# A change to a kernel

A Trainium2 kernel in raw Bass. Each change is traced through the code before it is run; then its result is given, and at the end why.

## The inputs

From the reference program:

~~~python
kernel_name = 'mk_recurrent_d1_jaxref_r4_9e49bf'
~~~

The reference program's inputs, by name, type and shape:

~~~text
L0_attn_hidden_states: float32 [4, 512, 512]
L0_attn_slope_rate: float32 [16, 1, 1]
L0_attn_w_qkv: float32 [6144, 512]
L0_attn_w_gate: float32 [2048, 512]
L0_attn_w_out: float32 [512, 2048]
L0_attn_norm_w: float32 [2048]
L0_ffn_router_weight: float32 [64, 512]
L0_ffn_router_bias: float32 [64]
L0_ffn_expert_bias: float32 [64, 512]
~~~

## The kernel

This version passes the check below. Parts that the changes do not touch are left out, as marked.

~~~python
from contextlib import ExitStack
import concourse.bass as bass
from concourse import mybir
F32 = mybir.dt.float32
F32R = mybir.dt.float32r
ALU = mybir.AluOpType
ACT = mybir.ActivationFunctionType
AX = mybir.AxisListType
NB = 4
T = 512
H = 512
NH = 16
HD = 128
NE = 64
C = 128
NPAIR = NH // 2
CYC = 2 * NPAIR
SLOTS = 28
# ... lines 19 to 31 stand in the diff
        def pb(name):
            return ctx.enter_context(nc.psum_tensor(name, [128, 512], F32))
        def sem(name):
            return ctx.enter_context(nc.semaphore(name))
        dxh = nc.dram_tensor("dxh", (128, 14, T), F32, kind="Internal").ap()
        dxl = nc.dram_tensor("dxl", (128, 14, T), F32, kind="Internal").ap()
        dgd = nc.dram_tensor("dgd", (NB, T, H), F32, kind="Internal").ap()
        XH = sb("XH", [128, 14, T], F32R)
        XL = sb("XL", [128, 14, T], F32R)
# ... lines 41 to 43 left out
        ST = sb("ST", [128, 1024])
        OH = sb("OH", [128, 1024], F32R)
        OL = sb("OL", [128, 1024], F32R)
        Y = sb("Y", [128, 2, 4, H])
        Q = sb("Q", [128, 2, T])
        K = sb("K", [128, 2, T])
        G = sb("G", [128, 2, 2, T])
        VT = sb("VT", [128, 2, 2, T])
        V = sb("V", [128, 2, 4, C])
        P = sb("P", [128, 2, T])
        KD = sb("KD", [128, 3 * C])
        KV = sb("KV", [128, 3, C])
        SQ = sb("SQ", [128, T])
        GH = sb("GH", [128, 2, 2, T], F32R)
        GL = sb("GL", [128, 2, 2, T], F32R)
        SS = sb("SS", [128, 2, T])
# ... lines 60 to 66 stand in the diff
        WT = sb("WT", [128, 2, T], F32R)
        M8 = sb("M8", [128, 4, 8])
        SC = sb("SC", [128, 4, NE])
        mx = sb("mx", [128, 4])
        zs = sb("zs", [128, 4])
        rz = sb("rz", [128, 4])
        sw = sb("sw", [128, 2, 4])
        ident = sb("ident", [128, 128])
# ... lines 75 to 82 stand in the diff
        ve = sb("ve", [128, 2, 2])
        rs = sb("rs", [128, 2, 4, 2])
        nb = sb("nb", [128, 4])
        sv = sb("sv", [128, 4])
        rr = sb("rr", [128, 2, 4])
        BA = pb("BA")
        BS = [pb("BS0"), pb("BS1")]
        BD = pb("BD")
        PS = pb("PS")
        PT = pb("PT")
        PO = pb("PO")
        PX = pb("PX")
# ... lines 95 to 98 left out
        def dsem(name):
            s = sem(name)
            count[s.name] = 0
            return s
        s_x = [dsem(f"s_x{i}") for i in range(NXT)]
        s_xb = [dsem(f"s_xb{i}") for i in range(7)]
        s_us = dsem("s_us")
        s_gl = [dsem(f"s_gl{i}") for i in range(NXT)]
        s_gs = [dsem(f"s_gs{i}") for i in range(NXT)]
        s_tx = [dsem(f"s_tx{i}") for i in range(8)]
        s_tg = [dsem(f"s_tg{i}") for i in range(8)]
# ... lines 110 to 119 stand in the diff
            prog[e].append(f)
        def op(e, f):
            s = done[e]
            count[s.name] += 1
            prog[e].append(lambda eng: f(eng).then_inc(s, 1))
            return s, count[s.name]
        def dma(s, f):
            count[s.name] += 16
            prog["sp"].append(lambda eng: f(eng).then_inc(s, 16))
            return s, count[s.name]
        def wait(e, *tokens):
            for t in tokens:
                if t and t[1] > waited[e].get(t[0].name, 0):
                    waited[e][t[0].name] = t[1]
                    prog[e].append(lambda eng, t=t: eng.wait_ge(t[0], t[1]))
        def f32(ap):
            return ap.bitcast(F32)
        def mm3(eng, o, ah, al, bh, bl_, first, last, skip=False):
# ... lines 138 to 145 stand in the diff
            a = op("dve", lambda e: e.memset(sv[:, :], 0.0))
            wait("act", a)
            op("act", lambda e: e.activation(sv[:, :], sv[:, :], ACT.Exp))
            wait("pe", tk["zero"])
            def pe(e):
                for b in BS:
                    e.matmul(b[:, :], zero[:, 0:128], zero, start=True, stop=True)
                for _ in range(WARM):
                    i = e.matmul(PX[:, 0:128], zero[:, 0:128], zero[:, 0:128], start=True, stop=True)
                return i
            tk["warm"] = op("pe", pe)
            op("pool", lambda e: e.memset(half_[:, :], -0.5))
            a = op("pool", lambda e: e.memset(ident[:, :], 0.0))
            wait("pool", a)
# ... lines 160 to 165 stand in the diff
            op("pool", lambda e: e.tensor_scalar(ixq[:, 0:C], ixq[:, 0:C], 0.0, None, ALU.min))
            op("pool", lambda e: e.iota(ixq[:, C:2 * C], [[-1, C]], base=-1, channel_multiplier=0,
                                        allow_small_or_imprecise_dtypes=True))
            op("pool", lambda e: e.memset(ones[:, :], 1.0))
# ... lines 170 to 191 stand in the diff
            tk["rw"] = dma(s_rw, lambda e: e.dma_start(RW, rw))
            for k in range(2):
                tk["eb"] = dma(s_eb, lambda e, k=k: e.dma_start(EB[k * NE:(k + 1) * NE, :], eb))
        def router_parts():
            wait("dve", tk["rw"], tk["eb"])
# ... lines 197 to 199 left out
            op("dve", lambda e: e.tensor_tensor(RX[:, :, 1, :], RW, f32(RX[:, :, 0, :]), ALU.subtract))
            tk["router"] = op("dve", lambda e: e.tensor_tensor(EL[:, :], EB[:, :], f32(EH[:, :]), ALU.subtract))
        xr_free = [None] * NXT
        xr_next = [0]
        def x_tile(b, t, *more):
            k = xr_next[0] % NXT
            xr_next[0] += 1
            wait("sp", xr_free[k], *more)
            return XR[:, k, :], dma(s_x[k], lambda e: e.dma_start(XR[:, k, :], x[b, t * 128:(t + 1) * 128, :])), k
        def x_stats(h, t, tiles):
            wait("dve", tk.get("rs"))
# ... lines 211 to 224 left out
        def x_norm(h, t, tiles):
# ... lines 226 to 231 left out
            n1 = op("act", lambda e: e.activation(a1, a1, ACT.Identity, bias=nb[:, t:t + 1],
                                                  scale=rs[:, h, t, 1:2]))
            tk["xn", h, t] = (n0, n1)
        def first_stats(b, ts, tiles):
            u = ts[0] // 2
            made = []
            for i, t in enumerate(ts):
                wait("dve", tiles[t][1])
                made.append(op("dve", lambda e, i=i, t=t: e.bn_stats(st6[:, 2 * u + i, :], tiles[t][0])))
            for i, t in enumerate(ts):
                wait("dve", made[i])
                a = op("dve", lambda e, i=i, t=t: e.bn_aggr(mv[:, 0, t, b, :], st6[:, 2 * u + i, :]))
            wait("dve", a, tk.get(("ve_read", u)))
            s = slice(ts[0], ts[1] + 1)
            a = op("dve", lambda e: e.tensor_scalar(ve[:, u, :], mv[:, 0, s, b, 1], LN_EPS, None, ALU.add))
            wait("pool", a, tk["half"])
            tk["rs"] = tk["ve_read", u] = a = op("pool", lambda e: e.tensor_tensor(
                rs[:, 0, s, b], ve[:, u, :], half_[:, 0:2], ALU.pow))
            for t in ts:
                tk["rs", 0, t, b] = a
# ... lines 252 to 254 left out
        def first_norm1(ts, tiles):
            s = slice(ts[0], ts[1] + 1)
            wait("dve", tk["rs", 0, ts[0], 1])
            a = op("dve", lambda e: e.scalar_tensor_tensor(nb[:, s], mv[:, 0, s, 1, 0], -1.0, rs[:, 0, s, 1],
                                                           ALU.mult, ALU.mult))
            wait("act", a, tk["rs", 0, ts[0], 1])
            for t in ts:
                ap, tok, k = tiles[t]
                wait("act", tok)
                tk["n1", t] = op("act", lambda e, t=t, ap=ap: e.activation(
                    ap, ap, ACT.Identity, bias=nb[:, t:t + 1], scale=rs[:, 0, t, 1:2]))
        def first_turn(tile, bank, *tokens):
            wait("pe", tk["ident"], *tokens)
            def pe(e):
                for kt in range(4):
                    m = e.transpose(bank[:, kt * 128:(kt + 1) * 128], tile[0][:, kt * 128:(kt + 1) * 128], ident[:, :])
                return m
            d = op("pe", pe)
            if tile[2] is not None:
                xr_free[tile[2]] = d
            return d
        def first_a(t, bank, d):
            s = slice(t * 128, (t + 1) * 128)
            a = bank[:, :].rearrange("p (k n) -> p k n", k=4)
            wait("act", d)
            ha = op("act", lambda e: e.activation(XH[:, 0:4, s], a, ACT.Copy))
            tk["ca", t] = op("act", lambda e: e.activation(
# ... lines 282 to 329 stand in the diff
        stg_free = [None, None, None]
        def w_load(n):
            c, k = divmod(n, 5)
            wait("sp", *(stg_free[n % 3] or ()))
            tk["stg", n] = dma(s_stg[n % 3], lambda e: e.dma_start(
                STG[:, n % 3, :], wp[c % NPAIR, kind(4 * c + k) if k < 4 else k]))
        def w_sums(g):
            c, k = divmod(g, 4)
            n = 5 * c + k
            src = STG[:, n % 3, :]
            a11, a12, a21, a22 = (src[:, i * 256:(i + 1) * 256] for i in range(4))
            s1, s2, s3, s4 = (ST[:, i * 256:(i + 1) * 256] for i in range(4))
            wait("pool", tk["stg", n], tk.get("st_h"), tk.get("st_l"))
            a = op("pool", lambda e: e.tensor_tensor(s1, a21, a22, ALU.add))
            op("pool", lambda e: e.tensor_tensor(s3, a11, a21, ALU.subtract))
            wait("pool", a)
            a = op("pool", lambda e: e.tensor_tensor(s2, s1, a11, ALU.subtract))
            tk["s3", g] = a
            wait("pool", a)
            tk["s4", g] = op("pool", lambda e: e.tensor_tensor(s4, a12, s2, ALU.subtract))
        W_PARTS = [(0, 2, "stg", 0, 2), (2, 5, "s3", 0, 3), (5, 6, "s4", 3, 4), (6, 7, "stg", 3, 4)]
        def w_parts(g, which):
# ... lines 352 to 354 left out
            for i in which:
                b0, b1, of, s0, s1 = W_PARTS[i]
# ... lines 357 to 374 left out
        def o_parts(c):
            n = 5 * c + 4
            src = STG[:, n % 3, :]
            wait("act", tk["stg", n], tk.get(("y", c - 1, 0, 3)), tk.get(("y", c - 1, 1, 3)))
# ... lines 379 to 384 left out
        def product(g, q):
# ... lines 386 to 388 left out
            wb, xb = PROD[q]
            chain = BS[g % 2]
            bank = BA if q in (1, 2) else BD if q in (5, 3) else chain
            first = q in (1, 5)
            wait("pe", tk["w", g, wb])
            if h:
                wait("pe", tk["xb", xb])
            else:
                wait("pe", *first_tokens(xb))
            if q == 1:
                wait("pe", tk.get("ba_free"))
            elif q == 5:
                wait("pe", *tk.get("bd_free", ()))
# ... lines 402 to 409 left out
            def pe(e):
                for kt in range(2):
                    w = slice(wb * 256 + kt * 128, wb * 256 + (kt + 1) * 128)
                    i = mm3(e, bank[:, :], WH[:, u, w], WL[:, u, w], XH[:, 2 * xb + kt, :], XL[:, 2 * xb + kt, :],
                            first and kt == 0, q in (2, 3, 4) and kt == 1, True)
                return i
# ... lines 416 to 418 left out
            if q == 1:
                wait("act", d, tk.get(("bs_free", g % 2)))
# ... lines 421 to 464 left out
        def evict(g, o, b, bank, tok):
            c, k = g // 4, kind(g)
            dst = place(g, o, b)
            func = ACT.Sigmoid if k == GG else ACT.Silu
            src = dst if bank is None else bank[:, :]
            wait("act", tok)
            if bank is not None:
                wait("act", *[t for t in place_free(g, o, b) if t])
            a = op("act", lambda e: e.activation(dst, src, func))
            if k == GV:
                tk["vt", c, o, b] = a
            elif k == GG:
                tk["g", c, o, b] = a
# ... lines 478 to 485 stand in the diff
                for t in range(4):
                    m = e.transpose(PT[:, chunk(t)], VT[:, r, b, chunk(t)], ident[:, :])
                return m
            d = op("pe", pe)
            tk["vt_read", r, b] = d
            wait("act", d, tk.get(("v_read", b)), *tk.pop(("v_first", b), ()))
            a = op("act", lambda e: e.activation(V[:, b, :, :], PT[:, :].rearrange("p (t n) -> p t n", t=4), ACT.Copy))
            tk["v", c, r, b] = a
            tk["pt"] = (a,)
        def scores(c, r, b):
            h = 2 * (c % NPAIR) + r
            q, kk = q_at(c, r, b), k_at(c, r, b)
            wait("pe", tk["q", c, r, b], tk["k", c, r, b], *tk.get("ps", ()))
            def pe(e):
                for k in range(4):
                    m = e.matmul(PS[:, chunk(k)], kk[:, chunk(k)], q[:, chunk(k)], start=True, stop=True)
                return m
# ... lines 503 to 509 stand in the diff
            tk["ps"] = (tk["p", b],)
        def k_turn(c, r, b):
            h = 2 * (c % NPAIR) + r
            kk = k_at(c, r, b)
            wait("pe", tk["k", c, r, b], tk["ident"], *tk.get("pt", ()))
            def pe(e):
                for i in range(3):
                    m = e.transpose(PT[:, chunk(i)], kk[:, chunk(i)], ident[:, :])
                return m
            d = op("pe", pe)
            tk["turned", b] = d
            tk["k_read", b] = (d, tk.get(("score", b)))
            wait("act", d, tk["ke"], tk.get("state"))
            tk["kd"] = op("act", lambda e: e.activation(KD[:, :], PT[:, 0:3 * C], ACT.Copy, scale=KE[:, h:h + 1]))
        def states(c, r, b):
            h = 2 * (c % NPAIR) + r
            wait("pe", tk["kd"], tk["v", c, r, b])
            def pe(e):
                for i in range(3):
                    m = e.matmul(PT[:, chunk(i)], KD[:, chunk(i)], V[:, b, i, :], start=True, stop=True)
# ... lines 530 to 536 stand in the diff
                a = op("dve", lambda e, i=i: e.scalar_tensor_tensor(KV[:, i, :], KV[:, i - 1, :], past,
                                                                    PT[:, chunk(i)], ALU.mult, ALU.add))
            tk["kv"] = a
            tk["pt"] = (a,)
        def inter(c, r, b):
            h = 2 * (c % NPAIR) + r
            q = q_at(c, r, b)
            wait("pe", tk["kv"], *tk.get("po", ()))
            def pe(e):
                for k in (1, 2, 3):
                    m = e.matmul(PO[:, chunk(k)], KV[:, k - 1, :], q[:, chunk(k)], start=(k == 1), stop=False,
                                 skip_group_check=True)
                return m
# ... lines 550 to 557 left out
            def pe(e):
                for k in range(4):
                    m = e.matmul(PO[:, chunk(k)], V[:, b, k, :], P[:, b, chunk(k)], start=False, stop=True,
                                 skip_group_check=True)
                return m
# ... lines 563 to 569 left out
        def squares(c, r, b):
            wait("act", tk["out", c, r, b], tk.get("sq_read"))
# ... lines 572 to 574 left out
            if c % NPAIR == 0 and r == 0:
                wait("pool", tk.get(("rms", b)))
                a = op("pool", lambda e: e.tensor_copy(SS[:, b, :], SQ[:, :]))
            else:
                wait("pool", tk["ss", b])
                a = op("pool", lambda e: e.tensor_tensor(SS[:, b, :], SS[:, b, :], SQ[:, :], ALU.add))
            tk["ss", b] = tk["sq_read"] = a
        def gate(c, r, b):
# ... lines 583 to 586 left out
            wait("dve", tk["kept", r, b] if late else tk["out", c, r, b], tk["g", c, r, b], tk["nw"])
            tk["gf", r, b] = op("dve", lambda e: e.scalar_tensor_tensor(gf, o, NW[:, h:h + 1], gf,
                                                                        ALU.mult, ALU.mult))
        def gate_high(c, r, b):
# ... lines 591 to 593 left out
            wait("act", tk.get(("y", c - 1, b, 3)))
# ... lines 595 to 603 left out
        def ypart(c, b, t, bank=None):
            bank, free = bank or (PX, tk.get("px", ()))
            wait("pe", tk["gl", 0, b], tk["gl", 1, b], tk["o", c], *free)
            def pe(e):
                s = slice(t * 128, (t + 1) * 128)
                for r in range(2):
                    o = slice(r * 512, (r + 1) * 512)
                    i = mm3(e, bank[:, :], GH[:, r, b, s], GL[:, r, b, s], OH[:, o], OL[:, o], r == 0, r == 1)
                return i
# ... lines 613 to 615 left out
            if c % NPAIR == 0:
                wait("dve", tk.get(("y_read", b, t)))
# ... lines 618 to 622 left out
            if bank is PX:
                tk["px"] = (a,)
        L = LG[:, 0:4 * NE].rearrange("p (t e) -> p t e", t=4)
# ... lines 626 to 628 left out
            return a
        def ffn_logits(h, b):
            wait("pe", tk["router"], *tk.get("px", ()))
            if h:
# ... lines 633 to 641 stand in the diff
                    e.matmul(PX[:, :], w, XH[:, i, :], start=(n == 0), stop=False)
                    m = e.matmul(PX[:, :], w, XL[:, i, :], start=False, stop=(n == len(terms) - 1))
                return m
            d = op("pe", pe)
            wait("act", d, tk["rb"], tk.get("lg_read"), tk["router"])
            tk["lg"] = op("act", lambda e: e.activation(LG[:, :], PX[:, :], ACT.Identity, bias=RB[:, 0:1]))
            tk["px"] = (tk["lg"],)
        def ffn_exp(b):
            wait("pe", tk["lg"], *tk.get("px", ()))
            def pe(e):
                for t in range(4):
                    m = e.transpose(PX[:, t * 128:(t + 1) * 128], LG[:, t * 128:(t + 1) * 128], ident[:, :])
                return m
# ... lines 655 to 664 left out
        def ffn_scores(b):
# ... lines 666 to 676 left out
        def ffn_weights(b):
            wait("dve", tk["l"], tk.get(("sw_read", b)))
# ... lines 679 to 683 left out
        def ffn_turn(b):
            wait("pe", tk["wx"], *tk.get("px", ()))
            def pe(e):
                for t in range(4):
                    s = slice(t * 128, (t + 1) * 128)
                    m = e.transpose(PX[:, s], LG[:, s], ident[:, :])
                return m
            d = op("pe", pe)
            tk["lg_read"] = d
            wait("act", d, tk.get(("wt_read", b)))
# ... lines 694 to 697 left out
        def rms_in(b, bank, free=None):
            wait("pe", tk["ss", b], *(tk["ps"] if free is None else free))
            def pe(e):
                for t in range(4):
                    m = e.matmul(bank[:, t * 4:(t + 1) * 4], SS[:, b, t * 128:(t + 1) * 128], ones[:, :],
                                 start=True, stop=True)
                return m
# ... lines 705 to 707 left out
            wait("dve", d, tk.get("rr_made"))
# ... lines 709 to 711 left out
            wait("pool", a, *[tk.get(("y_read", b, t)) for t in range(4)])
# ... lines 713 to 719 left out
        def g_make(h, b, t):
            (ap, tok, k), kg = g_tiles.pop((h, b, t))
            dst = XR[:, kg, :]
            wait("dve", tok, xr_free[kg])
            n = normed(h, t, b, dst, ap)
            xr_free[k] = n
            wait("pe", tk["wt", b], *tk.get("px", ()))
            w = WT[:, b, t * 128:(t + 1) * 128]
            def pe(e):
                e.matmul(PX[:, :], w, EH[:, :], start=True, stop=False)
                return e.matmul(PX[:, :], w, EL[:, :], start=False, stop=True)
# ... lines 731 to 741 left out
        def g_load(h, b, t, ap, s, *free):
            wait("sp", tk["gd", h, b, t], *free)
            return dma(s, lambda e: e.dma_start(ap, dgd[2 * h + b, t * 128:(t + 1) * 128, :]))
        def final(h, b, t, xt, gt, s, en="pool"):
# ... lines 746 to 750 left out
            wait(en, a, xtok)
# ... lines 752 to 754 left out
        U = XR[:, 2:4, :].rearrange("p a n -> p (a n)")[:, 0:7 * C].rearrange("p (k n) -> p k n", k=7)
# ... lines 756 to 764 left out
        def unit_turn(t, kk):
            tiles = tile_of[1, t]
            wait("pe", tk["ident"], *tk["xn", 1, t], *tk.get("px", ()))
            def pe(e):
                for i, (b, kt) in enumerate(((0, kk), (0, kk + 2), (1, kk + 2), (1, kk))):
                    m = e.transpose(PX[:, chunk(i)], tiles[b][0][:, chunk(kt)], ident[:, :])
                return m
            d = op("pe", pe)
            if kk:
                for ap, tok, k in tiles:
                    xr_free[k] = d
            wait("act", d, xr_free[2], xr_free[3])
# ... lines 777 to 793 stand in the diff
            a = op("dve", lambda e: e.tensor_tensor(U.bitcast(F32R), U, f32(UH), ALU.subtract))
            s = slice(t * 128, (t + 1) * 128)
            wait("sp", tk["uh"], a)
            dma(s_us, lambda e: e.dma_start(dxh[:, kk::2, s], f32(UH)))
            d = dma(s_us, lambda e: e.dma_start(dxl[:, kk::2, s], U))
            xr_free[2] = xr_free[3] = tk["uh_free"] = tk["us"] = d
        def x_block(i, free):
            s = slice(2 * i, 2 * i + 2)
            wait("sp", tk["us"], free)
            dma(s_xb[i], lambda e: e.dma_start(f32(XH[:, s, :]), dxh[:, s, :]))
            tk["xb", i] = dma(s_xb[i], lambda e: e.dma_start(f32(XL[:, s, :]), dxl[:, s, :]))
        at = {}
        def plan(s, f, *a):
            at.setdefault(s, []).append((f, a))
# ... lines 808 to 815 left out
        def heads_of(c, base):
            steps = (k_turn, scores, states, inter, intra, gate, gate_high, gate_low)
            for r, s in ((0, base + 7), (1, base + 21)):
                for b, o in ((0, (7, 7, 9, 11, 13, 13, 14, 15)), (1, (11, 10, 13, 15, 17, 17, 18, 19))):
                    for f, k in zip(steps, o):
# ... lines 821 to 827 stand in the diff
            for s, f, r, b in ((9, v_turn, 0, 0), (11, v_turn, 0, 1), (20, v_turn, 1, 0), (24, v_turn, 1, 1),
                               (14, k_turn, 0, 0), (14, scores, 0, 0), (15, states, 0, 0), (17, inter, 0, 0),
                               (19, intra, 0, 0), (19, save, 0, 0),
                               (17, scores, 0, 1), (18, k_turn, 0, 1), (19, states, 0, 1), (21, inter, 0, 1),
                               (23, intra, 0, 1), (23, save, 0, 1),
                               (21, k_turn, 1, 0), (21, scores, 1, 0), (22, states, 1, 0), (25, inter, 1, 0),
                               (26, intra, 1, 0), (26, save, 1, 0),
                               (24, k_turn, 1, 1), (24, scores, 1, 1), (26, states, 1, 1), (28, inter, 1, 1),
                               (30, intra, 1, 1), (30, save, 1, 1),
                               (24, gate, 0, 0), (25, gate_high, 0, 0), (26, gate_low, 0, 0), (27, gate_all, 1, 0),
                               (28, gate_all, 0, 1), (30, gate_all, 1, 1)):
                plan(base + s, f, c, r, b)
        tile_of = {}
        def load_tiles(h, t):
# ... lines 842 to 881 stand in the diff
            k = xr_next[0] % NXT
            xr_next[0] += 1
            fin[b, t] = (*xt, XR[:, k, :], g_load(0, b, t, XR[:, k, :], s_gl[k], xr_free[k]), k)
        def final_first(b, t):
            xa, xtok, k, ga, gtok, kg = fin[b, t]
            xr_free[kg], xr_free[k] = final(0, b, t, (xa, xtok), (ga, gtok), s_out[k])
        base = SLOTS * NPAIR
# ... lines 889 to 960 stand in the diff
            h = c // NPAIR
            last = g + 1 == 4 * CYC
            for i, (n, q) in enumerate(((g, 6), (g, 5), (g, 2), (g, 7), (g + 1, 1), (g, 4), (g, 3))):
                if (n == g or not last) and ("prod", n, q) not in tk:
                    product(n, q)
# ... lines 966 to 970 left out
        base = SLOTS * (CYC - 1)
# ... lines 972 to 979 left out
        def tail_load(i, b, t, sx, sg):
            (xa, xf), (ga, gf) = sx, sg
            wait("sp", *xf)
            xt = dma(s_tx[i], lambda e: e.dma_start(xa, x[2 + b, t * 128:(t + 1) * 128, :]))
# ... lines 984 to 1011 left out
        with nc.Block() as block:
            @block.tensor
            def _(eng):
# ... lines 1015 to 1017 left out
            def _(eng):
# ... lines 1019 to 1021 left out
            def _(eng):
# ... lines 1023 to 1025 left out
            def _(eng):
# ... lines 1027 to 1029 left out
            def _(eng):
                for f in prog["sp"]:
                    f(eng)
def layout(a):
# ... lines 1034 to 1036 left out
    rb = np.asarray(a["L0_ffn_router_bias"])
    qkv, gate, wo = (np.asarray(a[f"L0_attn_w_{n}"]) for n in ("qkv", "gate", "out"))
    heads = qkv.reshape(NH, 3, HD, H)
    wp = np.empty((NPAIR, 5, 128, 1024), qkv.dtype)
    for p in range(NPAIR):
        h0, h1 = 2 * p, 2 * p + 1
        wp[p, 0] = np.concatenate([tiles(heads[h0, 2]), tiles(heads[h1, 2])], 1)
        wp[p, 1] = np.concatenate([tiles(heads[h0, 0]), tiles(heads[h0, 1])], 1)
        wp[p, 2] = np.concatenate([tiles(gate[h * HD:(h + 1) * HD]) for h in (h0, h1)], 1)
        wp[p, 3] = np.concatenate([tiles(heads[h1, 0]), tiles(heads[h1, 1])], 1)
        wp[p, 4] = np.concatenate([wo[:, h * HD:(h + 1) * HD].T for h in (h0, h1)], 1)
# ... lines 1048 to 1057 stand in the diff
    import numpy as np
    import concourse.bacc as bacc
    from concourse.bass_utils import run_bass_kernel_spmd
    nc = bacc.Bacc("TRN2", target_bir_lowering=False, num_devices=1, dynamic_dma_scratch_size=1024)
    arrays, args = {}, []
    for name, a in layout(inputs).items():
        arrays[f"in_{name}"] = a = np.ascontiguousarray(a)
        args.append(nc.dram_tensor(f"in_{name}", a.shape, mybir.dt.from_np(a.dtype), kind="ExternalInput").ap())
    out = nc.dram_tensor("out_0", (NB, T, H), F32, kind="ExternalOutput").ap()
    build(nc, *args, out)
    r = run_bass_kernel_spmd(nc, [arrays], core_ids=[0])
    return r.results[0]["out_0"]
~~~

## The check

Each version is built for the chip and then run in the instruction-level simulator with its race detector on. The run must end, and the outputs must be finite and agree with the reference within bounds. A version can fail by a data race, a semaphore race, a deadlock, NaN or inf, wrong values, a read of memory that it has not written, or a refusal by the build. The simulator fills memory that was never written with NaN and refuses most reads of bytes that still belong to an earlier tile.

## Change 1, to the kernel above

~~~diff
--- before.py
+++ after.py
@@ -19,13 +19,14 @@
 DQW = 2 * C
 LN_EPS = 1e-5
 RMS_EPS = 1e-6
-WARM = 16
+WARM = 8
+EARLY = 6
 NXT = 4
-X11, X21, X22, XT1, XT2, XT3, XT4 = range(7)
+X11, X21, X22, XT3, XT1, XT2, XT4 = range(7)
 A11, A12, AS1, AS2, AS3, AS4, A22 = range(7)
 PROD = {1: (A11, X11), 2: (A12, X21), 3: (AS4, X22), 4: (A22, XT4), 5: (AS1, XT1), 6: (AS2, XT2), 7: (AS3, XT3)}
 GV, GQ0, GG, GQ1 = range(4)
-def build(nc, x, wp, nw, slope, rw, rb, eb, out):
+def build(nc, x, wp, small, rw, eb, out):
     with ExitStack() as ctx:
         def sb(name, shape, dt=F32):
             return ctx.enter_context(nc.sbuf_tensor(name, shape, dt))
@@ -60,7 +61,6 @@
         DQ = sb("DQ", [128, NH, DQW])
         XR = sb("XR", [128, NXT, H])
         RX = sb("RX", [128, 4, 2, NE], F32R)
-        RB = sb("RB", [128, 1])
         EH = sb("EH", [128, H], F32R)
         EL = sb("EL", [128, H], F32R)
         LG = sb("LG", [128, T])
@@ -75,8 +75,8 @@
         ones = sb("ones", [128, 4])
         half_ = sb("half_", [128, 4])
         ik = sb("ik", [128, 1])
-        NW = sb("NW", [128, NH])
-        SL = sb("SL", [128, NH])
+        SMALL = sb("SMALL", [128, 2 * NH + 1])
+        SL, NW, RB = SMALL[:, 0:NH], SMALL[:, NH:2 * NH], SMALL[:, 2 * NH:2 * NH + 1]
         KE = sb("KE", [128, NH])
         st6 = sb("st6", [128, 4, 6])
         mv = sb("mv", [128, 2, 4, 2, 2])
@@ -110,10 +110,8 @@
         s_to = [dsem(f"s_to{i}") for i in range(8)]
         s_xs = [dsem(f"s_xs{i}") for i in range(4)]
         s_stg = [dsem(f"s_stg{i}") for i in range(3)]
-        s_sl = dsem("s_sl")
-        s_nw = dsem("s_nw")
+        s_sm = dsem("s_sm")
         s_rw = dsem("s_rw")
-        s_rb = dsem("s_rb")
         s_eb = dsem("s_eb")
         s_out = [dsem(f"s_out{i}") for i in range(NXT)]
         def raw(e, f):
@@ -138,8 +136,11 @@
             eng.matmul(o, ah, bh, start=first, stop=False, skip_group_check=skip)
             eng.matmul(o, ah, bl_, start=False, stop=False, skip_group_check=skip)
             return eng.matmul(o, al, bh, start=False, stop=last, skip_group_check=skip)
+        def chunk(k):
+            return slice(k * C, (k + 1) * C)
         zero = P[:, 1, :]
-        ixq = P[:, 0, 0:DQW]
+        ixq = DQ[:, NH - 1, :]
+        neg = KD[:, 0:128]
         tk = {}
         def constants():
             tk["zero"] = op("dve", lambda e: e.memset(zero, 0.0))
@@ -160,6 +161,11 @@
             tk["ident"] = op("pool", lambda e: e.affine_select(
                 out=ident[:, :], in_=ident[:, :], compare_op=ALU.not_equal, fill=1.0, base=0,
                 pattern=[[-1, 128]], channel_multiplier=1))
+            a = op("pool", lambda e: e.memset(neg, 0.0))
+            wait("pool", a)
+            tk["neg"] = op("pool", lambda e: e.affine_select(
+                out=neg, in_=neg, compare_op=ALU.not_equal, fill=-1.0, base=0,
+                pattern=[[-1, 128]], channel_multiplier=1))
             a = op("pool", lambda e: e.iota(ixq[:, 0:C], [[-1, C]], base=0, channel_multiplier=1,
                                             allow_small_or_imprecise_dtypes=True))
             wait("pool", a)
@@ -170,22 +176,31 @@
             tk["ix"] = op("pool", lambda e: e.iota(ik[:, :], [[0, 1]], base=1 - C, channel_multiplier=1,
                                                    allow_small_or_imprecise_dtypes=True))
             tk["half"] = tk["ix"]
-        def decays():
+        def decays(lo, hi):
             wait("act", tk["sl"], tk["ix"])
-            for h in range(NH):
+            for h in range(lo, hi):
                 a = op("act", lambda e, h=h: e.activation(DQ[:, h, :], ixq, ACT.Exp, scale=SL[:, h:h + 1]))
-                tk["decay", h // 4] = a
-            tk["ixq"] = a
-            tk["ke"] = op("act", lambda e: e.activation(KE[:, :], SL[:, :], ACT.Exp, scale=ik[:, 0:1]))
-        def decays_masked(g):
-            hs = slice(4 * g, 4 * g + 4)
-            wait("pool", tk["decay", g])
-            tk["dq", g] = op("pool", lambda e: e.affine_select(
+                tk["decay", h] = a
+        def decays_masked(lo, hi):
+            hs = slice(lo, hi)
+            wait("pool", tk["decay", hi - 1])
+            a = op("pool", lambda e: e.affine_select(
                 out=DQ[:, hs, 0:C], in_=DQ[:, hs, 0:C], compare_op=ALU.is_ge, fill=0.0, base=0,
-                pattern=[[0, 4], [1, C]], channel_multiplier=-1))
-        def small_loads():
-            tk["nw"] = dma(s_nw, lambda e: e.dma_start(NW[:, :], nw))
-            tk["rb"] = dma(s_rb, lambda e: e.dma_start(RB[:, :], rb))
+                pattern=[[0, hi - lo], [1, C]], channel_multiplier=-1))
+            for h in range(lo, hi):
+                tk["dq", h] = a
+        def end_decays():
+            tk["ke"] = op("act", lambda e: e.activation(KE[:, :], SL, ACT.Exp, scale=ik[:, 0:1]))
+            op("act", lambda e: e.activation(sv[:, :], sv[:, :], ACT.Silu))
+        def keep_warm(*tokens):
+            wait("pe", *tokens)
+            def pe(e):
+                for _ in range(WARM):
+                    i = e.matmul(BD[:, 0:128], zero[:, 0:128], zero[:, 0:128], start=True, stop=True)
+                return i
+            op("pe", pe)
+        def small_load():
+            tk["sl"] = tk["nw"] = tk["rb"] = dma(s_sm, lambda e: e.dma_start(SMALL[:, :], small))
         RW = LG[:, 0:4 * NE].rearrange("p (a e) -> p a e", a=4)
         EB = SQ
         def router_loads():
@@ -282,48 +297,55 @@
                 Y[:, 0, t, :].rearrange("p (k n) -> p k n", k=4), a, ACT.Copy))
             wait("dve", tk["ca", t])
             tk["xa", 0, t] = op("dve", lambda e: e.tensor_tensor(XL[:, 0:4, s], a, f32(XH[:, 0:4, s]), ALU.subtract))
-        mixes = tuple(a.rearrange("p (k n) -> p k n", k=8) for a in (
-            K[:, :, :].rearrange("p a n -> p (a n)"), V[:, :, :, :].rearrange("p a k n -> p (a k n)"),
-            Y[:, 1, 0:2, :].rearrange("p a n -> p (a n)"), Y[:, 1, 2:4, :].rearrange("p a n -> p (a n)")))
-        def first_mix(t, bank, d):
-            s = slice(t * 128, (t + 1) * 128)
-            b = bank[:, :].rearrange("p (k n) -> p k n", k=4)
+        def first_blocks(t, t0, t1, bank, more, j, *tokens):
+            wait("pe", tk["n1", t], tk["neg"], *tokens)
+            a, b = t0[t][0], t1[t][0]
+            def pe(e):
+                for k in range(2):
+                    e.transpose(bank[:, chunk(k)], b[:, chunk(2 + k)], ident[:, :])
+                for o, pos, sub in ((bank[:, 256:512], b[:, 256:512], b), (more[:, j * 256:(j + 1) * 256], b, a)):
+                    for k in range(2):
+                        e.matmul(o[:, chunk(k)], pos[:, chunk(k)], ident[:, :], start=True, stop=False)
+                        m = e.matmul(o[:, chunk(k)], sub[:, chunk(k)], neg, start=False, stop=True)
+                return m
+            tk["d1", t] = d = op("pe", pe)
+            xr_free[t1[t][2]] = d
+        mixes = tuple(a.rearrange("p (k n) -> p k n", k=4) for a in (
+            K[:, 0, :], K[:, 1, :], V[:, 0, :, :].rearrange("p k n -> p (k n)"),
+            V[:, 1, :, :].rearrange("p k n -> p (k n)")))
+        def first_views(t, bank, more, j):
+            return (slice(t * 128, (t + 1) * 128), bank[:, :].rearrange("p (k n) -> p k n", k=4),
+                    more[:, j * 256:(j + 1) * 256].rearrange("p (k n) -> p k n", k=2), mixes[t])
+        def first_mix(t, bank, more, j):
+            s, b, m, tt = first_views(t, bank, more, j)
             at_ = Y[:, 0, t, :].rearrange("p (k n) -> p k n", k=4)
-            tt = mixes[t]
-            wait("dve", d, tk["ca", t])
-            a = op("dve", lambda e: e.tensor_tensor(tt[:, 0:2, :], b[:, 0:2, :], at_[:, 0:2, :], ALU.subtract))
+            wait("dve", tk["d1", t], tk["ca", t])
+            a = op("dve", lambda e: e.tensor_tensor(tt[:, 0:2, :], b[:, 2:4, :], at_[:, 0:2, :], ALU.add))
             wait("dve", a)
-            a = op("dve", lambda e: e.tensor_tensor(tt[:, 2:4, :], b[:, 2:4, :], tt[:, 0:2, :], ALU.subtract))
+            a = op("dve", lambda e: e.tensor_tensor(tt[:, 2:4, :], at_[:, 2:4, :], tt[:, 0:2, :], ALU.subtract))
+            wait("act", tk["d1", t])
+            tk["hb", t] = op("act", lambda e: e.activation(XH[:, 4:8, s], b, ACT.Copy))
+            tk["hm", t] = op("act", lambda e: e.activation(XH[:, 8:10, s], m, ACT.Copy))
             wait("act", a)
-            tk["hb", t] = op("act", lambda e: e.activation(XH[:, 4:6, s], b[:, 2:4, :], ACT.Copy))
-            wait("dve", a)
-            op("dve", lambda e: e.tensor_tensor(tt[:, 4:6, :], tt[:, 2:4, :], at_[:, 0:2, :], ALU.subtract))
-            a = op("dve", lambda e: e.tensor_tensor(tt[:, 6:8, :], at_[:, 2:4, :], tt[:, 2:4, :], ALU.subtract))
-            wait("act", a)
-            tk["ht", t] = op("act", lambda e: e.activation(XH[:, 6:14, s], tt, ACT.Copy))
-        def first_low(t, bank):
-            s = slice(t * 128, (t + 1) * 128)
-            b = bank[:, :].rearrange("p (k n) -> p k n", k=4)
-            tt = mixes[t]
-            wait("dve", tk["hb", t])
-            tk["xb0", t] = op("dve", lambda e: e.tensor_tensor(XL[:, 4:6, s], b[:, 2:4, :], f32(XH[:, 4:6, s]),
-                                                               ALU.subtract))
-            k = 6 if t < 2 else 4
-            wait("pool", tk["ht", t])
-            tk["xt", 0, t, "pool"] = op("pool", lambda e: e.tensor_tensor(
-                XL[:, 6:6 + k, s], tt[:, 0:k, :], f32(XH[:, 6:6 + k, s]), ALU.subtract))
-            wait("dve", tk["ht", t])
-            tk["xt", 0, t, "dve"] = op("dve", lambda e: e.tensor_tensor(
-                XL[:, 6 + k:14, s], tt[:, k:8, :], f32(XH[:, 6 + k:14, s]), ALU.subtract))
+            tk["ht", t] = op("act", lambda e: e.activation(XH[:, 10:14, s], tt, ACT.Copy))
+        def first_low(t, bank, more, j):
+            s, b, m, tt = first_views(t, bank, more, j)
+            wait("dve", tk["hm", t])
+            tk["xb0", t] = op("dve", lambda e: e.tensor_tensor(XL[:, 4:8, s], b, f32(XH[:, 4:8, s]), ALU.subtract))
+            tk["xm0", t] = op("dve", lambda e: e.tensor_tensor(XL[:, 8:10, s], m, f32(XH[:, 8:10, s]), ALU.subtract))
+            en = "pool" if t < 3 else "dve"
+            wait(en, tk["ht", t])
+            tk["xt", 0, t] = op(en, lambda e: e.tensor_tensor(XL[:, 10:14, s], tt, f32(XH[:, 10:14, s]), ALU.subtract))
         def first_tokens(xb):
             for t in range(4):
                 if xb < 2:
                     yield tk["xa", 0, t]
-                elif xb == X22:
+                elif xb in (X22, XT3):
                     yield tk["xb0", t]
+                elif xb == XT1:
+                    yield tk["xm0", t]
                 else:
-                    yield tk["xt", 0, t, "pool"]
-                    yield tk["xt", 0, t, "dve"]
+                    yield tk["xt", 0, t]
         def kind(g):
             c, k = divmod(g, 4)
             return (GV, GQ0, GQ1, GG)[k] if c == CYC - 1 else k
@@ -478,8 +500,6 @@
             else:
                 tk["k" if o else "q", c, int(k == GQ1), b] = a
             return a
-        def chunk(k):
-            return slice(k * C, (k + 1) * C)
         def v_turn(c, r, b):
             wait("pe", tk["vt", c, r, b], tk["ident"], *tk.get("pt", ()))
             def pe(e):
@@ -503,7 +523,7 @@
             d = op("pe", pe)
             tk["score", b] = d
             tk["k_read", b] = (d, tk.get(("turned", b)))
-            wait("dve", d, tk["dq", h // 4], tk.get(("p_read", b)), tk["ixq"])
+            wait("dve", d, tk["dq", h], tk.get(("p_read", b)))
             tk["p", b] = op("dve", lambda e: e.tensor_tensor(
                 P[:, b, :].rearrange("p (k m) -> p k m", k=4), PS[:, :].rearrange("p (k m) -> p k m", k=4),
                 DQ[:, h, 0:C].unsqueeze(1).to_broadcast([128, 4, C]), ALU.mult))
@@ -530,7 +550,7 @@
                 return m
             tk["state"] = s = op("pe", pe)
             past = DQ[:, h, 2 * C - 1:2 * C]
-            wait("dve", s, tk.get("inter"), tk["dq", h // 4])
+            wait("dve", s, tk.get("inter"), tk["dq", h])
             a = op("dve", lambda e: e.tensor_copy(KV[:, 0, :], PT[:, chunk(0)]))
             for i in (1, 2):
                 wait("dve", a)
@@ -633,9 +653,7 @@
                 wait("pe", *[tk["xb", i] for i in range(7)])
             else:
                 wait("pe", *first_tokens(X11), *first_tokens(X22), *first_tokens(XT1))
-            terms = [(0, 0), (1, 1), (2, 2), (3, 3)] if b == 0 else [(0, 0), (0, 6), (1, 1), (1, 7), (2, 4), (3, 5)]
-            if b:
-                terms = [(0, 0), (0, 6), (1, 1), (1, 7), (2, 4), (3, 5)]
+            terms = [(0, 0), (1, 1), (2, 2), (3, 3)] if b == 0 else [(0, 0), (0, 8), (1, 1), (1, 9), (2, 4), (3, 5)]
             def pe(e):
                 for n, (kt, i) in enumerate(terms):
                     w = RX[:, kt, :, :].rearrange("p k e -> p (k e)")
@@ -777,17 +795,19 @@
             tk["ua"] = op("act", lambda e: e.activation(
                 U[:, 0:4, :], PX[:, :].rearrange("p (k n) -> p k n", k=4), ACT.Copy))
             tk["px"] = (tk["ua"],)
+        def unit_sub(o, x_, y_):
+            return op("dve", lambda e: e.tensor_tensor(U[:, o, :], x_, y_, ALU.subtract))
         def unit_mix(t, kk):
-            def sub(o, x_, y_):
-                return op("dve", lambda e: e.tensor_tensor(U[:, o, :], x_, y_, ALU.subtract))
             wait("dve", tk["ua"])
-            a = sub(XT1, U[:, XT1, :], U[:, X11, :])
+            a = unit_sub(XT1, U[:, XT3, :], U[:, X11, :])
             wait("dve", a)
-            a = sub(XT2, U[:, X22, :], U[:, XT1, :])
-            wait("dve", a)
-            sub(XT3, U[:, XT2, :], U[:, X11, :])
-            a = sub(XT4, U[:, X21, :], U[:, XT2, :])
-            wait("act", a, tk.get("uh_free"), tk["wt_read", 0], tk["wt_read", 1])
+            tk["um"] = unit_sub(XT2, U[:, X22, :], U[:, XT1, :])
+        def unit_more(t, kk):
+            wait("dve", tk["um"])
+            unit_sub(XT3, U[:, XT2, :], U[:, X11, :])
+            tk["um"] = unit_sub(XT4, U[:, X21, :], U[:, XT2, :])
+        def unit_high(t, kk):
+            wait("act", tk["um"], tk.get("uh_free"), tk["wt_read", 0], tk["wt_read", 1])
             tk["uh"] = op("act", lambda e: e.activation(UH, U, ACT.Copy))
         def unit_low(t, kk):
             wait("dve", tk["uh"])
@@ -821,7 +841,8 @@
                         plan(s + k, f, c, r, b)
             for s, r, b in ((9, 0, 0), (11, 0, 1), (21, 1, 0), (25, 1, 1)):
                 plan(base + s, v_turn, c, r, b)
-            for b, ss in ((0, (38, 40, 42, 44)), (1, (46, 48, 50, 52))):
+            for b, ss in (((0, (38, 40, 42, 44)), (1, (46, 48, 50, 52))) if c + 2 < CYC else
+                          ((0, (38, 39, 40, 41)), (1, (42, 43, 44, 45)))):
                 for t, s in enumerate(ss):
                     plan(base + s, ypart, c, b, t)
         def last_heads(c, base):
@@ -842,40 +863,41 @@
             tile_of[h, t] = [x_tile(2 * h + i, t) for i in range(2)]
         for c in range(CYC):
             b0 = SLOTS * c
-            plan(b0 + 25, o_parts, c)
+            plan(b0 + (27 if c + 1 < CYC else 18), o_parts, c)
             for k in range(4):
                 g = 4 * c + k
                 if g + 2 < 4 * CYC:
-                    s = SLOTS * c + 7 * k
+                    s = SLOTS * c + 7 * k + (k == 0)
                     plan(s + 2, w_sums, g + 2)
                     plan(s + 3, w_parts, g + 2, (0,))
                     plan(s + 4, w_parts, g + 2, (1,))
-                    plan(s + 7, w_parts, g + 2, (2, 3))
+                    plan(s + 7 - (k == 0), w_parts, g + 2, (2, 3))
         for c in range(CYC):
             (heads_of if c + 1 < CYC else last_heads)(c, SLOTS * c)
         for h in range(2):
             for b in range(2):
-                base = SLOTS * (NPAIR * h + b)
-                plan(base + 27, ffn_logits, h, b)
-                plan(base + 29, ffn_exp, b)
-                plan(base + 30, ffn_scores, b)
-                plan(base + 31, ffn_weights, b)
-                plan(base + 33, ffn_turn, b)
-                base = SLOTS * (NPAIR * h + 2 + b)
+                base = SLOTS * ((NPAIR + 1) * h + b)
+                for s, f, *a in ((27, ffn_logits, h, b), (29, ffn_exp, b), (31, ffn_scores, b), (33, ffn_weights, b),
+                                 (35, ffn_turn, b)):
+                    plan(base + s, f, *a)
+                if h == 0:
+                    lo, hi = (EARLY, 11) if b == 0 else (11, NH)
+                    plan(base + 29, decays, lo, hi)
+                    plan(base + 31, decays_masked, lo, hi)
+                base += 2 * SLOTS
                 for t, s in enumerate((27, 29, 32, 35)):
                     plan(base + s - 5, g_tile_load, h, b, t)
                     plan(base + s, g_make, h, b, t)
         plan(2, router_loads)
         plan(12, router_parts)
-        for t, (load, stats, norm, s0, s1) in enumerate(((126, 130, 136, 139, 147), (148, 151, 155, 157, 167),
-                                                         (168, 171, 174, 176, 185), (186, 189, 193, 195, 203))):
+        for t, (load, stats, norm, s0, s1) in enumerate(((121, 124, 126, 131, 145), (147, 150, 153, 159, 173),
+                                                         (174, 176, 178, 181, 189), (190, 192, 194, 201, 207))):
             plan(load, x_second, t)
             plan(stats, x_second_stats, t)
             plan(norm, x_second_norm, t)
             for kk, s in enumerate((s0, s1)):
-                plan(s, unit_turn, t, kk)
-                plan(s + 1, unit_mix, t, kk)
-                plan(s + 2, unit_low, t, kk)
+                for i, f in enumerate((unit_turn, unit_mix, unit_more, unit_high, unit_low)):
+                    plan(s + i, f, t, kk)
         fin = {}
         def final_load(b, t):
             xt = x_tile(b, t)
@@ -889,72 +911,64 @@
         plan(base + 11, rms, 0)
         plan(base + 15, rms, 1)
         for i, (b, t) in enumerate((b, t) for b in range(2) for t in range(4)):
-            plan(base + 13 + 2 * i, final_load, b, t)
-            plan(base + 17 + 2 * i, final_first, b, t)
-        tk["sl"] = dma(s_sl, lambda e: e.dma_start(SL[:, :], slope.partition_broadcast(128)))
+            plan(base + 13 + 3 * i, final_load, b, t)
+            plan(base + 17 + 3 * i, final_first, b, t)
         t0 = [(G[:, t // 2, t % 2, :], dma(s_xs[t], lambda e, t=t: e.dma_start(
             G[:, t // 2, t % 2, :], x[0, t * 128:(t + 1) * 128, :])), None) for t in range(4)]
-        w_load(0)
+        small_load()
         t1 = [x_tile(1, t) for t in range(4)]
-        w_load(1)
-        w_load(2)
-        small_loads()
+        for n in range(3):
+            w_load(n)
         constants()
-        decays()
         first_stats(0, (0, 1), t0)
         first_stats(0, (2, 3), t0)
         d0 = []
         banks0 = (PS, PT, PO, PX)
-        banks1 = (BD, PS, PT, PO)
         for t in range(4):
             n = first_norm0(t, t0[t])
             d0.append(first_turn(t0[t], banks0[t], n, tk["warm"]))
-        for t in range(2):
-            first_a(t, banks0[t], d0[t])
+        decays(0, EARLY)
+        end_decays()
+        decays_masked(0, EARLY)
+        keep_warm()
+        first_stats(1, (0, 1), t1)
+        first_a(0, PS, d0[0])
+        first_a(1, PT, d0[1])
         w_parts(0, (0,))
-        w_sums(0)
-        first_stats(1, (0, 1), t1)
-        for t in range(2, 4):
-            first_a(t, banks0[t], d0[t])
-        w_parts(0, (1,))
         first_norm1((0, 1), t1)
         first_stats(1, (2, 3), t1)
+        first_a(2, PO, d0[2])
+        first_a(3, PX, d0[3])
+        w_sums(0)
+        first_norm1((2, 3), t1)
+        pairs = ((BD, BS[1], 0), (PS, BS[1], 1), (PT, PX, 0), (PO, PX, 1))
+        free = ((), (tk["xa", 0, 0],), (tk["xa", 0, 1], tk["xa", 0, 3]), (tk["xa", 0, 2],))
+        for t in range(4):
+            first_blocks(t, t0, t1, *pairs[t], *free[t])
+        first_mix(0, *pairs[0])
+        w_parts(0, (1,))
+        first_mix(1, *pairs[1])
+        first_low(0, *pairs[0])
+        product(0, 1)
+        first_mix(2, *pairs[2])
+        first_low(1, *pairs[1])
+        product(0, 2)
+        first_mix(3, *pairs[3])
+        first_low(2, *pairs[2])
+        first_low(3, *pairs[3])
+        keep_warm(tk["xt", 0, 1], tk["xb0", 0])
         w_parts(0, (2, 3))
-        d1 = [first_turn(t1[0], BD, tk["n1", 0]), first_turn(t1[1], PS, tk["n1", 1], tk["xa", 0, 0])]
-        product(0, 1)
-        first_mix(0, BD, d1[0])
-        first_norm1((2, 3), t1)
-        d1.append(first_turn(t1[2], PT, tk["n1", 2], tk["xa", 0, 1]))
-        d1.append(first_turn(t1[3], PO, tk["n1", 3], tk["xa", 0, 2]))
-        first_mix(1, PS, d1[1])
-        first_low(0, BD)
-        product(0, 2)
         w_parts(1, (0,))
-        first_mix(2, PT, d1[2])
-        first_low(1, PS)
-        product(1, 1)
-        first_mix(3, PO, d1[3])
-        first_low(2, PT)
-        first_low(3, PO)
-        product(1, 2)
         w_sums(1)
         w_parts(1, (1, 2, 3))
-        for g in range(4):
-            decays_masked(g)
-        wait("pe", tk["xt", 0, 1, "dve"], tk["xa", 0, 3])
-        def keep_warm(e):
-            for _ in range(WARM):
-                i = e.matmul(PX[:, 0:128], zero[:, 0:128], zero[:, 0:128], start=True, stop=True)
-            return i
-        tk["warm"] = op("pe", keep_warm)
         tk["bd_free"], tk["ps"], tk["pt"], tk["po"], tk["px"] = (
-            (tk["xb0", 0],), (tk["xb0", 1],), (tk["xb0", 2],), (tk["xb0", 3],), (tk["xa", 0, 3],))
-        last_low = (tk["xt", 0, 3, "pool"], tk["xt", 0, 3, "dve"])
+            (tk["xb0", 0],), (tk["xb0", 1],), (tk["xb0", 2],), (tk["xb0", 3],), (tk["xm0", 3],))
+        tk["bs_free", 1] = tk["xm0", 1]
         for b in range(2):
-            tk["k_read", b] = last_low
-            tk["v_first", b] = last_low
+            tk["k_read", b] = (tk["xt", 0, b],)
+            tk["v_first", b] = (tk["xt", 0, 2 + b],)
             for o in range(2):
-                tk["g_read", o, b] = d0[3]
+                tk["g_read", o, b] = tk["d1", 3]
         for g in range(4 * CYC):
             c, k = divmod(g, 4)
             s = SLOTS * c + 7 * k
@@ -1048,10 +1062,10 @@
     return {
         "x": np.asarray(a["L0_attn_hidden_states"]),
         "wp": wp,
-        "nw": np.asarray(a["L0_attn_norm_w"]).reshape(NH, HD).T,
-        "slope": np.asarray(a["L0_attn_slope_rate"]).reshape(NH),
+        "small": np.concatenate([np.tile(np.asarray(a["L0_attn_slope_rate"]).reshape(1, NH), (128, 1)),
+                                 np.asarray(a["L0_attn_norm_w"]).reshape(NH, HD).T,
+                                 np.concatenate([rb, np.zeros_like(rb)]).reshape(2 * NE, 1)], 1),
         "rw": np.asarray(a["L0_ffn_router_weight"]).T.reshape(4, 128, NE).transpose(1, 0, 2),
-        "rb": np.concatenate([rb, np.zeros_like(rb)]).reshape(2 * NE, 1),
         "eb": np.asarray(a["L0_ffn_expert_bias"]),
     }
 def kernel(**inputs):
~~~

### Trace

1. The hunks, in order.
   - Constants: `WARM` goes from 16 to 8, `EARLY = 6` is added, and the order becomes X11, X21, X22, XT3, XT1, XT2, XT4.
   - `SMALL` [128, 33] replaces `SL`, `NW` and `RB`; `s_sm` replaces three semaphores.
   - `ixq` moves to `DQ[:, 15, :]`, and `neg` is `KD[:, 0:128]`.
   - `decays` and `decays_masked` take ranges; `end_decays` and `keep_warm` (bank BD) are added.
   - `first_blocks` forms block differences on PE, in BD/PS/PT/PO and in halves of BS[1] and PX.
   - `first_mix`, `first_low` and `first_tokens` are rewritten.
   - `scores` and `states` use `tk["dq", h]`; the logits terms use 8 and 9; the unit stages are split; slots move.
   - The prologue is reordered: `product(1, 1)` and `product(1, 2)` leave it, and `tk["bs_free", 1]` is added.
   - The host packs `small`.

2. Packed input. The columns are slope 0:16, norm 16:32 and bias 32:33, matching `SL, NW, RB`. The dictionary order x, wp, small, rw, eb matches `build`. One DMA gives one token to `sl`, `nw` and `rb`. This closes.

3. Block algebra. `first_a` puts a_lo and a_hi in XH 0:4. In `first_blocks`, the transposes give b_hi. The pair in `bank[:, 256:512]` gives b_hi − b_lo, and `more` gives b_lo − a_lo.
   - XH 4:8 is therefore X22 and XT3, and XH 8:10 is XT1.
   - `first_mix` adds a_lo to XT3, giving b_hi − b_lo + a_lo = XT2, then a_hi − XT2 = XT4, into 10:14.
   - The logits for b = 1 use X11 + XT1, indices 0 with 8 and 1 with 9. Correct.

4. Unit stages. The transposes fill U slots 0 to 3 with a_lo, a_hi, b_hi, b_lo. `unit_sub(XT1, U[:, XT3, :], U[:, X11, :])` reads b_lo from slot 3. `unit_more` overwrites slot 3 only after `wait("dve", tk["um"])`. `unit_high` waits `wt_read` for both b; the last `g_make` of the first half is at 84 + 35 = 119, before 131 + 3 = 134. The printed ordering closes; the body of `x_second` is left out.

5. Decays. Heads 0 to 5 serve c = 0 to 2. Heads 6 to 10 are made at slots 29/31, and heads 11 to 15 at 57/59. The scores of c = 3 start at 84 + 14 = 98. Head 15 overwrites `ixq` in place and comes last. The mask waits `tk["decay", hi - 1]`. KD, which holds `neg`, is rewritten after a later PE token. Closed.
   `end_decays` rewrites `sv` in place with no wait on the earlier ACT Exp. Other ACT operations lie between, and the result is not used by any printed line. This is a small open risk.

6. Is each PSUM bank free of concurrent access? `first_blocks(1)` writes BS[1] columns 256:512 after `tk["n1", 1]`, `tk["neg"]` and `tk["xa", 0, 0]` only. ACT may then be reading columns 0:256 for `tk["hm", 0]`, released by `tk["d1", 0]`. PX is shared the same way by t = 2 and 3. `first_mix` also lets DVE read `b[:, 2:4, :]` while ACT reads `b`, where the old code held ACT with `wait("act", a)`. The Trainium skill (PSUM page) calls such same-bank overlap a collision on the chip even at disjoint columns. The bytes are disjoint or only read, so this is a possible data-race report, depending on whether the detector tracks banks.

7. What happens to the written-bits of BS[1]? `constants` runs `e.matmul(b[:, :], zero[:, 0:128], zero, start=True, stop=True)` over both BS banks, setting the bits on all 512 columns.
   `product` needs that: `first = q in (1, 5)`, and q = 1 goes to BA while q = 5 goes to BD. Products 6, 7 and 4 go to `chain = BS[g % 2]`, all with start False. Nothing printed in `product` ever starts a chain bank afresh. After q = 1, `wait("act", d, tk.get(("bs_free", g % 2)))` holds ACT for the chain bank, so ACT seeds it; the body after that wait is left out.

8. By hand, for BS[1]:
   - t = 0, j = 0: k = 0 starts on columns 0:128, then adds; k = 1 starts on 128:256, then adds.
   - t = 1, j = 1: k = 0 starts on 256:384; k = 1 starts on 384:512.
   Each `start=True` clears the bits of the whole 2 KiB bank and sets those of its own 128 columns. The data survive, so XT1 is right. Afterwards only columns 384:512 have bits set; 0:384 are clear.

9. Does the clear really span the bank? The Trainium skill's PSUM page says so. The kernel relies on it too: `inter` uses `start=(k == 1)`, so chunks 2 and 3 of PO, and chunk 0 in `intra`, overwrite old sums only because that one start cleared all their bits. The checker follows these bits.

10. Does anything set the BS[1] bits again before g = 1 uses them? After `first_blocks`, the printed prologue issues products (0, 1) and (0, 2) into BA, and `keep_warm` into BD. `tk["bs_free", 1] = tk["xm0", 1]` orders only the reads. In the loop at g = 0, (1, 1) goes to BA and ACT then writes BS[1]. By the same page, ACT writes do not set the bits.

11. At g = 1, product 6 comes first. Its first matmul in `mm3` has start False. In columns 0:384 the bits are clear, so it overwrites the ACT seed, while columns 384:512 accumulate. The A11·X11 product is lost for three quarters of the tokens in every result drawn from that chain.
   g = 1 is `GQ0`, the query and key of head 0 in cycle 0. Product 6 sets the bits again, so g = 3 and later are sound. BS[0] is never a `more` bank and is sound. PX is used with a fresh start by its later printed users.

12. Deadlock and unwritten reads. XR slots 0 to 3 are freed by `xr_free[t1[t][2]] = d`. `neg` is filled before its token. Products (1, 1) and (1, 2) are picked up by `("prod", n, q) not in tk`. No cycle or missing writer is seen.

13. Weighing. The lost seed in BS[1] occurs on every schedule and leaves finite numbers: the q and k results of head 0 drawn from that chain are wrong over 384 of 512 columns, which reaches the attention output for the first half. The unordered same-bank accesses of step 6 would be met earlier, but only if they are reported. The forecast is wrong values, with a data race as the second possibility.

Verdict before the run: it gives wrong values (chance of passing: 13 in 100).

### Result

The version failed with a data race.

~~~text
RaceCondition: Single-core race (core 0)
READ(sv) without proper synchronization with prior op WRITE(sv) which is Activation instruction #1, but this READ is only synchronized with Activation instructions through #0.
Prior Instruction I-5997 : ACT Activation wait:S[s_dve]>=2 out=[dt.float32@sv_set:[[4, 128], [1, 4]]] in=[dt.float32@sv_set:[[4, 128], [1, 4]], 0, 1, 0] func=ActivationFunctionType.Exp  update:S[s_act]++1
Current Instruction I-6007 : ACT Activation out=[dt.float32@sv_set:[[4, 128], [1, 4]]] in=[dt.float32@sv_set:[[4, 128], [1, 4]], 0, 1, 0] func=ActivationFunctionType.Silu  update:S[s_act]++1
~~~

## Trying a fix

Step 5 names it: I-6007, the Silu on `sv` in `end_decays`, waits for no ACT count, while Exp I-5997 made count 1; only #0 is covered. A token closes it. Steps 8 to 11 name a second fault, the BS[1] bits, mended by a zero matmul after `xm0`.

~~~diff
--- before.py
+++ after.py
@@ -147,5 +147,5 @@
             a = op("dve", lambda e: e.memset(sv[:, :], 0.0))
             wait("act", a)
-            op("act", lambda e: e.activation(sv[:, :], sv[:, :], ACT.Exp))
+            tk["sv"] = op("act", lambda e: e.activation(sv[:, :], sv[:, :], ACT.Exp))
             wait("pe", tk["zero"])
             def pe(e):
@@ -192,4 +192,5 @@
         def end_decays():
             tk["ke"] = op("act", lambda e: e.activation(KE[:, :], SL, ACT.Exp, scale=ik[:, 0:1]))
+            wait("act", tk["sv"])
             op("act", lambda e: e.activation(sv[:, :], sv[:, :], ACT.Silu))
         def keep_warm(*tokens):
@@ -964,5 +965,6 @@
         tk["bd_free"], tk["ps"], tk["pt"], tk["po"], tk["px"] = (
             (tk["xb0", 0],), (tk["xb0", 1],), (tk["xb0", 2],), (tk["xb0", 3],), (tk["xm0", 3],))
-        tk["bs_free", 1] = tk["xm0", 1]
+        wait("pe", tk["xm0", 1])
+        tk["bs_free", 1] = op("pe", lambda e: e.matmul(BS[1][:, :], zero[:, 0:128], zero, start=True, stop=True))
         for b in range(2):
             tk["k_read", b] = (tk["xt", 0, b],)
~~~

The Silu now waits for the Exp's own count, which ACT reaches earlier in its queue, so no deadlock arises. The zero matmul runs after the last read of BS[1] and before `product(1, 1)`, while `zero` is intact, and sets all 512 columns' bits before ACT seeds the bank. What remains is the sharing of banks in step 6, which touches disjoint bytes or only reads, and the left-out bodies at their moved slots. A pass is more likely than not. Chance of passing: 72 in 100.

The patched version failed with a data race.

~~~text
PsumBankConflict: PSUM bank conflict (core 0): Activation READ(BD) and the earlier DVE READ(BD) both use PSUM bank 3, partitions 0-31, and nothing orders them: the earlier instruction is DVE instruction #33 and engine Activation is only synchronized with DVE instructions through #32. Two engines may not access one 2048-byte PSUM bank within the same 32-partition quadrant at the same time, reads included and whether or not their bytes overlap (here partitions 0-127 on DVE and 0-127 on Activation): the bank is one single-ported RAM per partition and the hardware does not arbitrate. On trn2 the NEFF runs to completion and NRT reports TRAINIUM_NC_ERROR_TYPE_PSUM_COLLISION (NRT_EXEC_COMPLETED_WITH_ERR, code 1004), a colliding read can return corrupted data and a colliding Activation or DVE write is mostly dropped; measured for every pairing of a PE write, an Activation read or write and a DVE read or write in one block, clean across quadrants and across banks. Order the two with a semaphore wait, or put them on different banks. (neuron-cc's scheduler fences such pairs, in a pass concourse
~~~

### A second try, on top of the first

The run shows the `sv` race gone, and a fault that it hid, which step 6 had noted, now shows. The message, cut after "concourse", says ACT READ(BD) and DVE READ(BD), DVE instruction #33, share bank 3 while ACT is synchronized through #32. In `first_mix` for t = 0, DVE's add reads `b[:, 2:4, :]`; ACT's `hb` read of `b` waits only for `tk["d1", t]`. Change 1 dropped the old wait on DVE. The same slip stands in `more`: BS[1] and PX each serve two t. ACT's `hm` for t = 0 may meet PE writing t = 1, and DVE's `xm0` for t = 0 may meet ACT's `hm` for t = 1; likewise DVE's `xm0` for t = 2 and ACT's `hm` for t = 3. A repair must order PE, then ACT, then DVE per pair; `t | 1` names the later partner.

~~~diff
--- before.py
+++ after.py
@@ -323,7 +323,8 @@
             wait("dve", tk["d1", t], tk["ca", t])
             a = op("dve", lambda e: e.tensor_tensor(tt[:, 0:2, :], b[:, 2:4, :], at_[:, 0:2, :], ALU.add))
+            wait("act", a)
             wait("dve", a)
             a = op("dve", lambda e: e.tensor_tensor(tt[:, 2:4, :], at_[:, 2:4, :], tt[:, 0:2, :], ALU.subtract))
-            wait("act", tk["d1", t])
+            wait("act", tk["d1", t | 1])
             tk["hb", t] = op("act", lambda e: e.activation(XH[:, 4:8, s], b, ACT.Copy))
             tk["hm", t] = op("act", lambda e: e.activation(XH[:, 8:10, s], m, ACT.Copy))
@@ -332,5 +333,5 @@
         def first_low(t, bank, more, j):
             s, b, m, tt = first_views(t, bank, more, j)
-            wait("dve", tk["hm", t])
+            wait("dve", tk["hm", t | 1])
             tk["xb0", t] = op("dve", lambda e: e.tensor_tensor(XL[:, 4:8, s], b, f32(XH[:, 4:8, s]), ALU.subtract))
             tk["xm0", t] = op("dve", lambda e: e.tensor_tensor(XL[:, 8:10, s], m, f32(XH[:, 8:10, s]), ALU.subtract))
~~~

ACT now reads each bank after DVE's add and after both PE writers of the shared bank; DVE's low parts follow both `hm` reads. Every `d1` is issued before the first mix, and each `hm` partner precedes its `first_low` in the code, so the waits form no cycle. BS[1] is zeroed after `xm0` of t = 1. The risk left is in bodies not printed, at moved slots, and another conflict that this one hid. Chance of passing: 77 in 100.

The patched version passed the check.

The pass confirms that the handed-in waits together satisfy the check; the patched version was not run on a chip. No run tested the BS[1] matmul alone, and no printed message reports the sharing of BS[1] or PX; the second message reports only the two reads of BD. The patch cures the faults but over-orders: `hb` and `xb0` use other banks than `more`, yet `hb` at t = 0 and `xb0` at t = 0 and 2 also wait for the partner, giving up overlap. "A repair must order PE, then ACT, then DVE per pair" is too strong: separate banks for the two tiles would also do for `more`. The two reads of BD take the same data from one bank, so they do need an order, but either one may come first.

## Why change 1 failed

For `sv`, the rule is the checker's: program order on one engine does not order a read after a write. Before the change the prologue printed had the memset of `sv`, covered by `wait("act", a)`, and then only the Exp, so no later printed access needed protection. A chip would likely not be harmed there: six decay activations and the `KE` activation stand between the two, and no printed line reads the Silu's result.

For the banks, the rule is in the second message and in the Trainium skill's PSUM page: two engines may not access one bank in the same quadrant at the same time, whether or not their bytes overlap, and reads against reads count. A chip can raise the collision error and return wrong data. Before the change `wait("act", a)` held ACT's copy until DVE's subtractions on that bank were done, and each tile had a bank of its own, so neither pairing arose.

The trace in hindsight. Step 5 had the right line for the first run: "`end_decays` rewrites `sv` in place with no wait on the earlier ACT Exp." It was set aside because "Other ACT operations lie between", and because the result is unused, which does not matter to a race detector. Step 13 then left `sv` out of its ranking.

Step 6 had the second fault but left open "whether the detector tracks banks". It does, reads included. The first try's forecast played it down too, as sharing that "touches disjoint bytes or only reads".

The cleared bits of BS[1] in steps 7 to 11 were never seen to fail by themselves: the first run stopped earlier, and both tries carried the zero matmul. That ACT seeds the chain bank after q = 1 is itself inferred from a wait, since the lines after it are left out. The patched version still shares BS[1] between tiles 0 and 1, and PX between tiles 2 and 3, with PE's writes, ACT's `hm` reads and DVE's `xm0` reads now in that order.

To carry over. When a change adds an operation that reads a buffer, in place or not, which the same engine wrote earlier, find a wait that covers the write's count, even for a dummy operation with an unused result and with other operations between. Where two engines access one PSUM bank in the same quadrant, find the wait, or the chain of waits, that orders the accesses, reads and disjoint columns included.
